# A change to a kernel

A Trainium2 kernel in Tile. Each change is traced through the code before it is run; then its result is given, and at the end why.

## The kernel

This version passes the check below. Parts that the changes do not touch are left out, as marked.

~~~python
import math
from contextlib import ExitStack, contextmanager
from types import SimpleNamespace
import concourse.bass as bass
import concourse.tile as tile
import ml_dtypes
import numpy as np
from concourse import mybir
from concourse._compat import with_exitstack
F32 = mybir.dt.float32
BF16 = mybir.dt.bfloat16
I32 = mybir.dt.int32
# ... lines 13 to 16 left out
DRAM = bass.MemoryType.DRAM
P = 128
B, L, D = 4, 512, 128
N = B * L
NC = N // P
EPS = 1e-5
NEG = -1e10
H, HD = 16, 8
# ... lines 25 to 27 left out
PARTS, FAR, SHIFT = 6, 6 * HD, 60
INNER, STATE, KCONV = 256, 16, 4
E0, FF0 = 8, 512
NF0 = FF0 // P
E1, FF1 = 4, 704
NF1 = (FF1 + P - 1) // P
SLOT = 256
TILES0, TILES1 = ((2 * N - e) // SLOT + e for e in (E0, E1))
E2, FF2 = 8, 64
E3, FF3 = 16, 256
CAP3 = math.ceil(1.25 * N / E3)
SLOTS = E3 * CAP3
NSC = SLOTS // P
_COLS = {}
_at = 0
for _name, _n in (
    ("in_b", 4), ("conv_w", 2 * KCONV), ("conv_b", 2), ("dt_b", 2), ("A_log", 2 * STATE), ("D", 2),
    ("B_b", 1), ("C_b", 1), ("b1_2", E2 // 2), ("b1_3", E3 * 2), ("b2_3", E3), ("q_b", 1), ("k_b", 1),
):
    _COLS[_name] = (_at, _n)
    _at += _n
NCOLS = _at
_ROWS = {n: i for i, n in enumerate(("out_b0", "b_proj1", "gamma1", "beta1", "gamma2", "beta2", "v_b3", "out_b3", "gate_b0"))}
_CST = {}
# ... lines 52 to 58 stand in the diff
NCST = _at
_RT = {}
_at = 0
for _name, _n in (("before", P), ("ones", P), ("tile", TILES0), ("full", N // SLOT), ("carry", E0 * NC), ("part", 1)):
    _RT[_name] = (_at, _n)
    _at += _n
NRT = _at
def _constants():
    f = np.float32
    c = np.zeros((P, NCST), f)
    def put(name, v):
        at, n = _CST[name]
        c[:, at : at + n] = v
    i = np.arange(P)
    put("ident", np.eye(P))
    rot = np.zeros((P, P))
    for d in range(0, P, 2):
        rot[d + 1, d] = -1.0
        rot[d, d + 1] = 1.0
    put("rot", rot)
    put("tri", i[None, :] < i[:, None])
    for name, e in (("tri8", 8), ("tri4", 4)):
# ... lines 81 to 87 stand in the diff
        ("full", SLOT * np.arange(N // SLOT)), ("carry", np.tile(np.arange(NC) > 0, E0)),
        ("part", i[:, None]),
    ):
        at, n = _RT[name]
        route[:, at : at + n] = v
    th = np.repeat(f(1000.0) ** (f(-2.0) * np.arange(1, HD // 2 + 1, dtype=f) / f(HD)), 2).astype(f)
    args = np.arange(1, L + 1, dtype=f)[:, None] * th[None, :]
    rope = np.stack([np.tile(fn(args.astype(np.float64)).T, (H, 1)) for fn in (np.cos, np.sin)], axis=1).astype(f)
    kb = np.zeros((P, L), f)
    qb = np.zeros((P, NG, 2, L), f)
    pos = np.arange(L)
# ... lines 99 to 108 left out
                for m in range(2):
                    slope = 0.5 ** (4 * g + 2 * m + j)
                    qb[r, g, m] = sign * slope * (pos // P - b) * P
                    qb[r + 1, g, m] = sign * slope * (pos % P)
                    qb[r + 2, g, m] = -sign * slope
    dist = -np.abs(i[:, None] - i[None, :])
    diag = dist[:, None, :] * (0.5 ** np.arange(H))[None, :, None]
    mask = np.where(i[None, :] <= i[:, None], 0.0, NEG)
    b = np.concatenate([np.eye(P)[:, None], mask[:, None], diag], axis=1).astype(ml_dtypes.bfloat16)
    sel2 = np.zeros((PARTS, E2, E2, FF2), f)
    sel2[:3] = np.eye(E2)[None, :, :, None]
# ... lines 120 to 125 stand in the diff
    out = {"x": a["L0_attn_x"].reshape(N, D)}
    def t(x):
        return np.ascontiguousarray(x)
    def chunked(x, n):
        return t(x.reshape(n, P, -1).transpose(1, 0, 2))
    cols = np.zeros((P, NCOLS), f)
    def put(name, v):
        at, n = _COLS[name]
        cols[: v.shape[0], at : at + n] = v.reshape(v.shape[0], n)
    put("in_b", chunked(a["L0_attn_in_proj_b"], 4))
    put("conv_w", chunked(a["L0_attn_conv_w"].reshape(INNER, KCONV), 2))
    put("conv_b", chunked(a["L0_attn_conv_b"], 2))
    put("dt_b", chunked(a["L0_attn_dt_b"], 2))
    alog = a["L0_attn_A_log"].reshape(2, 4, 4, 8, STATE)
    put("A_log", t(alog.transpose(4, 3, 0, 2, 1)).reshape(P, 2 * STATE))
    put("D", chunked(a["L0_attn_D"], 2))
    for name in ("B_b", "C_b"):
        put(name, np.repeat(a[f"L0_attn_{name}"], 8)[:, None])
    put("b1_2", chunked(a["L2_ffn_b1"].reshape(-1), E2 // 2))
    put("b1_3", chunked(a["L3_ffn_b1"].reshape(-1), E3 * 2))
    put("b2_3", a["L3_ffn_b2"].T)
    qkv3 = a["L3_attn_qkv_w"].reshape(H, 3, HD, D)
    b3 = a["L3_attn_qkv_b"].reshape(H, 3, HD)
    for name, k in (("q_b", 0), ("k_b", 1)):
        put(name, b3[:, k].reshape(P, 1))
    out["cols"] = cols
    rows = np.zeros((len(_ROWS), D), f)
    for name, v in (
        ("out_b0", a["L0_attn_out_b"]), ("b_proj1", a["L1_attn_b_proj"]), ("gamma1", a["L1_attn_ln_gamma"]),
        ("beta1", a["L1_attn_ln_beta"]), ("gamma2", a["L2_attn_ln_gamma"]), ("beta2", a["L2_attn_ln_beta"]),
        ("v_b3", b3[:, 2].reshape(-1)), ("out_b3", a["L3_attn_out_b"]), ("gate_b0", a["L0_ffn_gate_b"]),
    ):
        rows[_ROWS[name], : v.size] = v
    out["rows"] = rows.reshape(1, -1)
    gates = [a["L0_ffn_gate_w"], a["L1_ffn_gate_w"][:E1].T, a["L2_ffn_gate_w"], a["L3_ffn_Wg"]]
    out["gates"] = t(np.concatenate(gates, axis=1))
    out["m_in"] = t(a["L0_attn_in_proj_w"].T)
    out["m_dt"] = chunked(a["L0_attn_dt_w"].T, 2)
    bc = np.concatenate([np.repeat(a["L0_attn_B_w"], 8, axis=0), np.repeat(a["L0_attn_C_w"], 8, axis=0)])
    out["m_bc"] = chunked(bc.T, 2)
    out["m_out"] = chunked(a["L0_attn_out_w"].T, 2)
    def attn(i, q, k, v, o):
        out[f"a{i}_qk"] = t(np.stack([q.reshape(D, D).T, k.reshape(D, D).T], axis=1))
        out[f"a{i}_vo"] = t(np.stack([v, o], axis=1))
    w = a["L1_attn_w_qkv"].T.reshape(3, H, HD, D)
    attn(1, w[0], w[1], w[2].reshape(D, D).T, a["L1_attn_w_proj"])
    w = a["L2_attn_w_in"].reshape(3, H, HD, D)
    attn(2, w[0], w[1], w[2].reshape(D, D).T, a["L2_attn_w_out"].T)
    attn(3, qkv3[:, 0], qkv3[:, 1], qkv3[:, 2].reshape(D, D).T, a["L3_attn_out_w"].T)
    w2 = a["L0_ffn_w2"].reshape(E0, NF0, P, D).transpose(0, 2, 1, 3).reshape(E0, P, NF0 * D)
    b1 = a["L0_ffn_b1"].reshape(E0, NF0, P).transpose(0, 2, 1)
    out["f0_w"] = t(np.concatenate([a["L0_ffn_w1"], w2, b1], axis=2).reshape(E0 * P, -1))
    for i, w1, w2 in ((1, "w1", "w2"), (2, "w1", "w2"), (3, "W1", "W2")):
        out[f"f{i}_w1"], out[f"f{i}_w2"] = a[f"L{i}_ffn_{w1}"], a[f"L{i}_ffn_{w2}"]
    pad = NF1 * P - FF1
    w1, w3 = (np.pad(out.pop("f1_w1") if n == "w1" else a["L1_ffn_w3"], ((0, 0), (0, 0), (0, pad))) for n in ("w1", "w3"))
    w2 = np.pad(out.pop("f1_w2"), ((0, 0), (0, pad), (0, 0))).reshape(-1, NF1, P, D).transpose(0, 2, 1, 3)
    w13 = np.stack([w.reshape(-1, D, NF1, P) for w in (w1, w3)], axis=3)
    out["f1_w"] = t(np.concatenate([w13.reshape(-1, D, 2 * NF1 * P), w2.reshape(-1, P, NF1 * D)], axis=2).reshape(-1, 3 * NF1 * P))
    out["f0_b2"], out["f2_b2"] = a["L0_ffn_b2"], a["L2_ffn_b2"]
    return out
@with_exitstack
def kernel_body(ctx: ExitStack, tc: tile.TileContext, ap: dict):
    nc = tc.nc
    act, dve, pool, pe = nc.scalar, nc.vector, nc.gpsimd, nc.tensor
    cpool = ctx.enter_context(tc.tile_pool(name="const", bufs=1))
    keep = ctx.enter_context(tc.tile_pool(name="keep", bufs=1))
    small = ctx.enter_context(tc.tile_pool(name="small", bufs=2))
    dram = ctx.enter_context(tc.tile_pool(name="dram", bufs=1, space=DRAM))
    psum = {}
# ... lines 196 to 210 stand in the diff
    for i in range(4):
        nc.sync.dma_start(out=x[:, 4 * i : 4 * i + 4, :], in_=xv[:, 4 * i : 4 * i + 4, :])
    cst = cpool.tile([P, NCST], F32, name="cst")
    nc.sync.dma_start(out=cst, in_=ap["c_main"])
    cols = cpool.tile([P, NCOLS], F32, name="cols")
    nc.sync.dma_start(out=cols, in_=ap["cols"])
    rows = cpool.tile([P, len(_ROWS), D], F32, name="rows")
    nc.sync.dma_start(out=rows.rearrange("p r d -> p (r d)"), in_=ap["rows"].to_broadcast([P, len(_ROWS) * D]))
    gates = cpool.tile([P, E0 + E1 + E2 + E3], F32, name="gates")
    nc.sync.dma_start(out=gates, in_=ap["gates"])
    own_bf = cpool.tile([P, 2 + H, P], BF16, name="own_bf")
# ... lines 222 to 225 left out
    def const(name):
        at, n = _CST[name]
        return cst[:, at : at + n]
    def col(name, i=0):
        at, _ = _COLS[name]
        return cols[:, at + i : at + i + 1]
    def row(name, n=4):
        r = _ROWS[name]
        return rows[:, r : r + 1, :].to_broadcast([P, n, D])
    ident = const("ident")
    zero = cpool.tile([P, D], F32, name="zero")
    pool.memset(zero, 0.0)
    xs = dram.tile([TILES0 * SLOT, D], F32, name="xs")
    pool.dma_start(
        out=xs.rearrange("(p k) d -> p k d", p=P), in_=zero[:, None, :].to_broadcast([P, TILES0 * SLOT // P, D])
# ... lines 241 to 247 left out
    def norm_stats(src):
        st = small.tile([P, NC, 6], F32, tag="ln_st", name="ln_st")
        mv = small.tile([P, NC, 2], F32, tag="ln_mv", name="ln_mv")
        for c in range(NC):
            dve.bn_stats(out=st[:, c, :], in_=src[:, c, :])
            dve.bn_aggr(out=mv[:, c, :], in_=st[:, c, :])
# ... lines 254 to 256 left out
        act.activation(sd, mv[:, :, 1], AF.Sqrt, bias=eps)
# ... lines 258 to 265 left out
    def normalize(dst, src, stats=None, chunks=range(NC)):
        mv, r = stats or norm_stats(src)
        for c in chunks:
            dve.tensor_scalar(dst[:, c, :], src[:, c, :], mv[:, c, 0:1], r[:, c : c + 1], ALU.subtract, ALU.mult)
    def transpose_chunks(dst, src, n, first=0):
        for q in range(first // 4, n // 4):
            pt = bank("py" if q % 2 and n == NC else "bank")
            for i in range(4):
                pe.transpose(pt[:, i * P : (i + 1) * P], src[:, 4 * q + i, :], ident)
            (act.copy if q % 2 else dve.tensor_copy)(dst[:, q * 512 : (q + 1) * 512], pt)
# ... lines 276 to 280 left out
    class Places:
# ... lines 282 to 286 left out
        def add(self, key, stages, after=None, gap=1, first=False):
            self.chains.append([self.now, key, stages, after, gap, not first])
        def waits(self, *keys):
            return any(c[1] in keys for c in self.chains)
        def work(self):
            for c in sorted(self.chains, key=lambda c: (c[5], c[0])):
                if c[0] <= self.now and not self.waits(c[3]):
                    got = next(c[2], None)
# ... lines 295 to 301 left out
        def need(self, key):
            while self.waits(key):
                for c in list(self.chains):
                    if c[1] == key:
                        self.need(c[3])
                        for _ in c[2]:
                            pass
                        self.end(c)
        def aside(self):
            if self.beside:
                got = next(self.beside[0], 0)
                if got == 0:
                    self.beside.pop(0)
                    got = None
                self.needs = got
        def place(self, second=False):
            bank_left = True
            for job in sorted(self.jobs, key=lambda j: j[0]):
                if job[0] <= self.now and bank_left:
                    got = next(job[1], None)
# ... lines 322 to 335 left out
    places = Places()
    def rows_norm(dst, src):
        st = small.tile([P, 4, 6], F32, tag="r_st", name="r_st")
        mv = small.tile([P, 4, 2], F32, tag="r_mv", name="r_mv")
        for c in range(4):
            dve.bn_stats(out=st[:, c, :], in_=src[:, c, :])
            dve.bn_aggr(out=mv[:, c, :], in_=st[:, c, :])
# ... lines 343 to 346 left out
        act.activation(r, ve, AF.Ln)
        act.activation(r, r, AF.Exp, scale=-0.5)
# ... lines 349 to 372 left out
    def exp_shifted(lg, e):
        mx = small.tile([P, NC], F32, tag="g_mx", name="g_mx")
        dve.tensor_reduce(mx, lg, AX.X, ALU.max)
        ex = small.tile([P, NC, e], F32, tag=f"g_ex{e}", name=f"g_ex{e}", bufs=1)
# ... lines 377 to 379 left out
    def over_sum(dst, v, e, of=None):
# ... lines 381 to 384 left out
    def top2(v, e, scratch):
# ... lines 386 to 394 left out
        sel = small.tile([P, NC, e], F32, tag="t2_sel", name="t2_sel")
# ... lines 396 to 398 left out
    def weighted_bias(acc, cw, b2, e, fp):
# ... lines 400 to 409 left out
    def moe0_gate(xnT, scratch):
# ... lines 411 to 414 left out
        sel = top2(lg, E0, scratch)
        ex = exp_shifted(lg, E0)
        dve.tensor_tensor(ex, ex, sel, ALU.mult)
        cw = small.tile([P, NC, E0], F32, tag="cw", name="cw")
        over_sum(cw, ex, E0)
        yield sel, cw
    class Routed:
# ... lines 422 to 429 left out
        def route(self, sel, cw):
            rp, wp, ne, tiles = self.rp, self.wp, self.e, self.tiles
# ... lines 432 to 445 left out
            last = upto.rearrange("p (e c) -> p e c", e=ne)[:, :, NC - 1]
# ... lines 447 to 491 left out
            dve.tensor_scalar(et, et, float(P), table_of("part"), ALU.mult, ALU.add)
            same = wp.tile([P, tiles], F32, name="same")
# ... lines 494 to 499 left out
        def scatter(self, rows):
            for c in range(NC):
                for a in range(2):
                    pool.indirect_dma_start(
                        out=xs[:, :], out_offset=self.at(a, c), in_=rows[:, c, :], in_offset=None,
                        bounds_check=self.tiles * SLOT - 1, oob_is_err=False,
                    )
                    yield "free"
        def load(self, k):
            if k < self.tiles:
                pool.indirect_dma_start(
                    out=self.w[k % len(self.w)], out_offset=None, in_=self.weights,
                    in_offset=bass.IndirectOffsetOnAxis(ap=self.expert[:, k : k + 1], axis=0),
# ... lines 513 to 518 left out
        def turned(self, k, copy):
            pt = bank()
            for h in range(2):
                pe.transpose(pt[:, h * P : (h + 1) * P], self.x[k][:, h, :], ident)
            self.x[k] = self.fp.tile([P, SLOT], F32, tag="xT", name="xT", bufs=2)
            copy(self.x[k], pt[:, :SLOT])
        def output(self, k, at, nf):
            h, w = self.h.pop(k), self.w[k % len(self.w)]
            py = bank("py")
            for i in range(2):
                cs = slice(i * P, (i + 1) * P)
                for f in range(nf):
                    pe.matmul(py[:, cs], h[:, f, cs], w[:, at + f * P : at + (f + 1) * P], start=(f == 0), stop=(f == nf - 1))
            yt = self.fp.tile([P, 2 * D], F32, tag="yt", name="yt", bufs=2)
            act.copy(yt, py[:, : 2 * D])
# ... lines 534 to 557 left out
        def gather(self, to, a, c):
            pool.indirect_dma_start(
                out=to, out_offset=None, in_=self.ys[:, :], in_offset=self.at(a, c),
                bounds_check=self.tiles * SLOT - 1, oob_is_err=False,
            )
    class Routed0(Routed):
        def __init__(self, fp):
            super().__init__(0, E0, TILES0, FF0 + NF0 * D + NF0, 3, fp, fp)
            self.fp = fp
        def hidden(self, k):
            w = self.w[k % len(self.w)]
            h = self.h[k] = self.fp.tile([P, NF0, SLOT], F32, tag="h", name="h", bufs=2)
            for f in range(0, NF0, 2):
                ph = bank()
                for g in (f, f + 1):
                    pe.matmul(ph[:, (g - f) * SLOT : (g - f + 1) * SLOT], w[:, g * P : (g + 1) * P], self.x[k], start=True, stop=True)
                for g in (f, f + 1):
                    b1 = w[:, FF0 + NF0 * D + g : FF0 + NF0 * D + g + 1]
                    act.activation(h[:, g, :], ph[:, (g - f) * SLOT : (g - f + 1) * SLOT], AF.Gelu, bias=b1)
    class Routed1(Routed):
        def __init__(self, rp, wp, s, xnT, rows):
            super().__init__(1, E1, TILES1, 3 * NF1 * P, 3, rp, wp)
            self.s, self.xnT, self.rows = s, xnT, rows
        def stages(self):
            while not places.over.issuperset((0, b) for b in range(B)):
                yield "free"
            lg, pv = gate_logits(E0, E1, self.xnT)
            act.copy(lg, pv)
            for q in range(4):
                cs = slice(4 * q, 4 * q + 4)
                pool.tensor_copy(self.rows[:, cs, :], self.s[:, cs, :])
            yield "dve"
            ex = exp_shifted(lg, E1)
            yield "dve"
            over_sum(ex, ex, E1)
            yield "dve"
            sel = top2(ex, E1, lambda sh: self.wp.tile(sh, F32, tag="t2", name="t2", bufs=2))
            yield "dve"
            dve.tensor_tensor(ex, ex, sel, ALU.mult)
            cw = small.tile([P, NC, E1], F32, tag="cw", name="cw")
            over_sum(cw, ex, E1)
            yield "dve"
            yield from self.route(sel, cw)
            for got in self.scatter(self.rows):
                yield got
                yield got
            for k in range(2):
                self.load(k)
                yield "free"
        def run(self, fp):
            self.fp = fp
            w13 = lambda k: self.w[k % len(self.w)][:, : 2 * NF1 * P].rearrange("p (f m j) -> p f m j", m=2, j=P)
            self.load(2)
            self.turned(0, dve.tensor_copy)
            for k in range(TILES1):
                h = self.h[k] = fp.tile([P, NF1, SLOT], F32, tag="h", name="h", bufs=2)
                wk = w13(k)
                for f in range(0, NF1, 2):
# ... lines 616 to 621 left out
                    act.activation(h[:, f : f + 2, :], ph[:, :, :SLOT], AF.Silu)
                    table[0] = "silu"
                    dve.tensor_tensor(h[:, f : f + 2, :], h[:, f : f + 2, :], ph[:, :, SLOT:], ALU.mult)
                    if f == 0 and k:
                        self.output(k - 1, 2 * NF1 * P, NF1)
                        self.load(k + 2)
                    if f == 2 and k + 1 < TILES1:
                        self.turned(k + 1, dve.tensor_copy)
                    places.now += 1
                    places.place()
            self.output(TILES1 - 1, 2 * NF1 * P, NF1)
    def layer0(ctx0, mp, fp, s_out, acc, xnT):
        w_in = mp.tile([P, 2 * INNER], F32, name="w_in")
        nc.sync.dma_start(out=w_in, in_=ap["m_in"])
        w_bc = mp.tile([P, 2, 2 * P], F32, name="w_bc")
        nc.sync.dma_start(out=w_bc, in_=ap["m_bc"])
        w_dt = mp.tile([P, 2, INNER], F32, name="w_dt")
        nc.sync.dma_start(out=w_dt, in_=ap["m_dt"])
        w_out = mp.tile([P, 2, D], F32, name="w_out")
# ... lines 641 to 651 stand in the diff
        def project_in(b):
            ts = slice(b * L, (b + 1) * L)
            t = batch[b]
            t["xc"] = mp.tile([P, 2, L], F32, tag="xc", name="xc", bufs=2)
            t["sz"] = mp.tile([P, 2, L], F32, tag="sz", name="sz", bufs=2)
            for o in range(2):
                px = bank()
# ... lines 659 to 673 stand in the diff
                pe.matmul(pz, w_in[:, zo : zo + P], xnT[:, ts], start=True, stop=True)
                act.activation(t["sz"][:, o, :], pz, AF.Silu, bias=col("in_b", 2 + o))
        def step_size(b, o):
            t = batch[b]
# ... lines 678 to 737 stand in the diff
            hc = st[n]["hc"] = sp.tile([P, L], F32, tag="hc", name="hc", bufs=6)
            pool.tensor_tensor(hc, h, batch[tiles[n][0]]["C"], ALU.mult)
        def sum_states(k):
            b, o, m, _ = tiles[4 * k]
# ... lines 742 to 757 stand in the diff
                cs = slice(i * P, (i + 1) * P)
                for o in range(2):
                    pe.matmul(po[:, cs], batch[b][f"yz{o}"][:, cs], w_out[:, o, :], start=(o == 0), stop=(o == 1))
            return lambda: dve.tensor_tensor(
# ... lines 762 to 769 stand in the diff
        def exp_ln():
            act.preload_act_table_set("natural_log_exp_and_others")
# ... lines 772 to 786 stand in the diff
        def turns(*bs):
            for b in bs:
                places.add((0, b), turn(b, s_out, acc, xnT), after=("y0", b))
        engines = {mybir.EngineType.PE, mybir.EngineType.Activation, mybir.EngineType.DVE, mybir.EngineType.Pool}
        with tc.manual_schedule(engines=engines | {mybir.EngineType.SP}):
            exp_ln()
            act.activation(A, cols[:, at : at + n], AF.Exp)
            stats = norm_stats(x)
            dve.tensor_scalar(A, A, -1.0, None, ALU.mult)
# ... lines 796 to 847 stand in the diff
                if n == DONE:
                    for k in range(B):
                        places.add(("y0", k), ex.results(k, acc, room, True), after=("y0", k - 1))
                    turns(0, 1)
                if r == 10 and b:
# ... lines 853 to 861 stand in the diff
                    sum_states(n // 4 - 1)
                while later.get(n):
                    fn, args = later[n].pop(0)
                    fn(*args)
                for _ in range(2):
                    places.work()
            sum_states(last // 4 - 1)
            while any(later.values()):
                now += 1
                while later.get(now):
                    fn, args = later[now].pop(0)
                    fn(*args)
            back(B - 1)()
            for k in range(B):
# ... lines 876 to 878 left out
    def attention(i, hp, lp, xnT, pads, vaug, s_io, done=lambda b: None):
        wqk = hp.tile([P, 2, P], F32, tag="wqk", name="wqk", bufs=2)
        nc.sync.dma_start(out=wqk, in_=ap[f"a{i}_qk"])
        wvo = hp.tile([P, 2, D], F32, tag="wvo", name="wvo", bufs=2)
# ... lines 883 to 889 left out
        if i == 3:
            qbs = hp.tile([P, 1], F32, name="qbs")
            dve.tensor_scalar(qbs, col("q_b"), QSCALE, None, ALU.mult)
        dense = {}
        groups = [(b, g) for b in range(B) for g in range(NG)]
        last = len(groups)
        st = [{} for _ in groups]
        outs = {}
        def pair(lhs, rhs, n, m, blk, lo, hi, rows, own):
            ps = wide()
            cs = slice(blk * P, (blk + 1) * P)
            for j in range(2):
                r = slice(64 * j, 64 * j + rows)
# ... lines 903 to 911 left out
        def values(b):
            vt = vaug[b % 2]
            pv = bank()
            for c in range(4):
                cs = slice(b * L + c * P, b * L + (c + 1) * P)
                pe.matmul(pv[:, c * P : (c + 1) * P], xnT[:, cs], wvo[:, 0, :], start=True, stop=True)
            if i == 3:
                vb = hp.tile([P, 4, D], F32, tag="room", name="room", bufs=2)
# ... lines 920 to 923 left out
            act.copy(vt[:, :, :, :HD], vsrc)
        def split(t, d, b):
            alone = i == 1 and b == 0
            tt = dve.tensor_tensor if alone else pool.tensor_tensor
            cp = dve.tensor_copy if i == 2 else act.copy
            cp(d[:, :, 0, :], t)
            tt(t, t, d[:, :, 0, :], ALU.subtract)
            yield
            cp(d[:, :, 1, :], t)
            tt(d[:, 0, 2, :], t[:, 0, :], d[:, 0, 1, :], ALU.subtract)
            tt(d[:, 1, 3, :], t[:, 1, :], d[:, 1, 1, :], ALU.subtract)
            cp(d[:, 0, 3:5, :], d[:, 0, 0:1, :].to_broadcast([P, 2, L]))
            cp(d[:, 1, 2:6:3, :], d[:, 1, 0:1, :].to_broadcast([P, 2, L]))
# ... lines 937 to 940 left out
        def project(b):
            places.need((i - 1, b))
            ts = slice(b * L, (b + 1) * L)
            w = wide()
            for m in range(2):
                pe.matmul(w[:, m, :], wqk[:, m, :], xnT[:, ts], start=True, stop=True)
            t = hp.tile([P, 2, L], F32, tag="qk", name="qk")
            if i == 3:
                act.activation(t[:, 0, :], w[:, 0, :], AF.Identity, bias=qbs, scale=QSCALE)
                act.activation(t[:, 1, :], w[:, 1, :], AF.Identity, bias=col("k_b"))
            else:
                act.activation(t[:, 0, :], w[:, 0, :], AF.Identity, scale=QSCALE)
                act.copy(t[:, 1, :], w[:, 1, :])
# ... lines 954 to 957 left out
            if i == 2:
                cos, sin = (rope[:, m : m + 1, :].to_broadcast([P, 2, L]) for m in range(2))
# ... lines 960 to 962 left out
                for m in range(2):
                    pe.matmul(w[:, m, :], const("rot"), t[:, m, :], start=True, stop=True)
# ... lines 965 to 969 left out
            parts.insert(0, (t, hp.tile([P, 2, PARTS, L], BF16, tag="parts", name="parts")))
            dense[b] = {}
            for kk, (_, d) in zip((("q", "k"), ("qr", "kr")), parts):
                dense[b].update({k: d[:, m].rearrange("p s t -> p (s t)") for m, k in enumerate(kk)})
            splits = [split(t, d, b) for t, d in parts]
            for _ in range(3):
                for sp in splits:
                    next(sp)
                yield 0
        def spread(n):
            b, g = groups[n]
            for kind in kinds:
# ... lines 982 to 985 left out
                st[n][kind] = pad
        def first_pass(n, qc, m):
            s = st[n]
            hi = (qc + 1) * P if causal else L
            ps = pair(s["q"], s["k"], n, m, qc, 0, hi, SHIFT if i == 3 else FAR, i != 2)
            if i == 2:
# ... lines 992 to 994 left out
                act.activation(e, ps, AF.Exp)
                dve.tensor_reduce(s["den"][:, qc, 2 * m : 2 * m + 2], e, AX.X, ALU.add)
            else:
                if qc == 0 and m == 0:
                    s["nm"] = hp.tile([P, 4, 4], F32, tag="nm", name="nm", bufs=2)
                dve.tensor_reduce(s["nm"][:, qc, 2 * m : 2 * m + 2], ps[:, :, :hi], AX.X, ALU.max, negate=True)
        def shift(n):
# ... lines 1002 to 1011 left out
            rows = hp.tile([12, L], BF16, tag="rows", name="rows", bufs=2)
# ... lines 1013 to 1024 left out
                s[kc] = hp.tile([P, 4, L], F32, tag="at", name="at", bufs=3)
# ... lines 1026 to 1139 left out
        act.activation(e, e, AF.Exp, scale=-1.0)
        act.activation(e, e, AF.Ln, bias=1.0)
        act.activation(e, e, AF.Exp, scale=-1.0)
# ... lines 1143 to 1157 left out
    def moe2(fp, xnT, acc, done):
        w1 = fp.tile([P, E2, FF2], F32, name="w1")
# ... lines 1160 to 1162 left out
        b2 = fp.tile([PARTS * E2, D], BF16, name="b2")
# ... lines 1164 to 1167 left out
        part = fp.tile([PARTS * E2, D], BF16, name="part")
# ... lines 1169 to 1174 left out
        while not places.over.issuperset((1, b) for b in range(B)):
# ... lines 1176 to 1179 left out
        ex = exp_shifted(lg, E2)
# ... lines 1181 to 1185 left out
        sel = top2(ex, E2, lambda sh: halves.pop())
# ... lines 1187 to 1190 left out
        cw = small.tile([P, NC, E2], F32, tag="cw", name="cw")
# ... lines 1192 to 1200 left out
        for tb in range(4):
            ts = slice(tb * L, (tb + 1) * L)
            pt = psum["one"].tile([P, 2 * L], BF16, tag="bank", name="bank", bufs=psum["bufs"]["bank"])
            rows = PARTS * E2
# ... lines 1205 to 1226 left out
            for i in range(4):
                cs = slice(i * P, (i + 1) * P)
                py = bank()
# ... lines 1230 to 1236 left out
    def moe3(rp, xn, xnT, y, done):
        while not places.over.issuperset((2, b) for b in range(B)):
# ... lines 1239 to 1250 left out
        ex = exp_shifted(lg, E3)
# ... lines 1252 to 1256 left out
        dve.tensor_tensor(ex, ex, const("iota")[:, None, :].to_broadcast([P, NC, E3]), ALU.mult)
# ... lines 1258 to 1260 left out
        pt = bank()
        pe.transpose(pt[: 2 * NC, :P], ve.rearrange("p a c -> p (a c)"), ident)
        veT = rp.tile([2 * NC, P], F32, name="veT")
        act.copy(veT, pt[: 2 * NC, :P])
        ved = dram.tile([2 * NC, P], F32, name="ved")
        nc.sync.dma_start(out=ved, in_=veT)
        vr, er = (rp.tile([P, SLOTS], F32, tag="long", name="long", bufs=2)[:, :N] for _ in range(2))
        flat = ved.rearrange("(a c) p -> a (c p)", a=2)
        nc.sync.dma_start(out=vr, in_=flat[0:1, :].to_broadcast([P, N]))
        nc.sync.dma_start(out=er, in_=flat[1:2, :].to_broadcast([P, N]))
        for _ in range(4):
# ... lines 1272 to 1276 left out
        same = rp.tile([P, N], BF16, name="same")
        for c in range(NC):
# ... lines 1279 to 1291 left out
            dve.scalar_tensor_tensor(
                tie, tie, 1.0, const("tri"), ALU.mult, ALU.mult, accum_out=rk[:, c, 2:3]
# ... lines 1294 to 1302 left out
        slot = rp.tile([P, NC], I32, name="slot")
        dve.tensor_copy(slot, sf)
        yield "free"
        def at_slot(c):
            return bass.IndirectOffsetOnAxis(ap=slot[:, c : c + 1], axis=0)
# ... lines 1308 to 1314 left out
        def load(e):
            if e < E3:
                w1 = rp.tile([P, FF3], F32, tag="w1", name="w1", bufs=2)
                nc.sync.dma_start(out=w1, in_=ap["f3_w1"][e])
                w2 = rp.tile([P, 2, D], F32, tag="w2", name="w2", bufs=3)
                nc.sync.dma_start(out=w2, in_=ap["f3_w2"][e].rearrange("(f p) d -> p f d", p=P))
                w[e] = (w1, w2)
        load(0)
        for _ in range(4):
# ... lines 1324 to 1333 left out
        for q in range(NSC // 4):
            pt = bank()
            for i in range(4):
                pe.transpose(pt[:, i * P : (i + 1) * P], pieces[q][:, i, :], ident)
# ... lines 1338 to 1344 left out
        def hidden(e):
            load(e + 1)
            ph = bank()
            pv = ph[:, : 2 * CAP3].rearrange("p (f s) -> p f s", f=2)
            es = slice(e * CAP3, (e + 1) * CAP3)
# ... lines 1350 to 1352 left out
            for f in range(2):
                act.activation(xb[:, f, :], pv[:, f, :], AF.Identity, bias=col("b1_3", 2 * e + f))
# ... lines 1355 to 1363 left out
        def gate(e):
            xb, u = hid[e]
            dve.scalar_tensor_tensor(xb, u, 1.0, xb, ALU.add, ALU.mult)
        def output(e):
            xb, _ = hid.pop(e)
            py = bank()
            for f in range(2):
                pe.matmul(py[:, :CAP3], w[e][1][:, f, :], xb[:, f, :], start=(f == 0), stop=(f == 1))
            dve.tensor_scalar(oT[:, e * CAP3 : (e + 1) * CAP3], py[:, :CAP3], 0.5, col("b2_3", e), ALU.mult, ALU.add)
        for e in range(E3 + 2):
            if e < E3:
                hidden(e)
            if 1 <= e <= E3:
                squash(e - 1)
                gate(e - 1)
            if e >= 2:
                output(e - 2)
            yield
        for q in range(NSC // 4):
            pt = bank()
            for i in range(4):
                pe.transpose(pt[:, i * P : (i + 1) * P], oT[:, q * 512 + i * P : q * 512 + (i + 1) * P], ident)
            og = rp.tile([P, 4, D], F32, tag="og", name="og", bufs=2)
            dve.tensor_copy(og.rearrange("p c d -> p (c d)"), pt)
            nc.sync.dma_start(out=obuf.rearrange("(c p) d -> p c d", p=P)[:, 4 * q : 4 * q + 4, :], in_=og)
            yield
        for c in range(NC):
            pool.indirect_dma_start(
                out=y[:, c, :], out_offset=None, in_=obuf[:, :], in_offset=at_slot(c),
                bounds_check=SLOTS - 1, oob_is_err=False,
            )
            if c % 4 == 3:
                done(c // 4)
# ... lines 1397 to 1407 stand in the diff
        pads = {k: blocks(hp, k) for k in ("q", "k")}
        for t in (*vaug, *(t for g in pads["q"] for t in g)):
            pool.memset(t, 0.0)
        for g in pads["k"]:
            for t in g:
                nc.sync.dma_start(out=t, in_=ap["c_kb"])
        for t in vaug:
            pool.memset(t[:, :, :, SUM : SUM + 1], 1.0)
        def room():
            return hp.tile([P, 4, D], F32, tag="room", name="room", bufs=2)
# ... lines 1418 to 1428 left out
        with ExitStack() as to3, tc.manual_schedule(engines=engines):
            rp = to3.enter_context(tc.tile_pool(name="route1", bufs=1))
            with tc.tile_pool(name="moe1w", bufs=1) as wp:
                routed = Routed1(rp, wp, s, xnT, acc)
                experts_done = []
                def end1(b):
                    places.add(("post", b), post_rows(1, s, b))
                    if experts_done:
                        places.add((1, b), turn(b, s, acc, xnT), after=("post", b))
                a1 = attention(1, hp, None, xnT, pads, vaug, s, end1)
                for _ in a1.first:
                    pass
# ... lines 1441 to 1449 left out
                with tc.tile_pool(name="moe1", bufs=1) as fp:
                    routed.run(fp)
            experts_done.append(True)
            use_exp()
            lp = to3.enter_context(tc.tile_pool(name="attn2", bufs=1))
            fp = to3.enter_context(tc.tile_pool(name="moe2", bufs=1))
            pads.update({k: blocks(lp, k) for k in ("qr", "kr")})
            def turn2(b):
                yield from post_rows(2, s, b)
                yield from turn(b, s, acc, xnT)
            def end2(b):
                places.add((2, b), turn2(b), after=("y2", b), gap=int(b < B - 1))
            done2 = both(end2)
            a2 = attention(2, hp, lp, xnT, pads, vaug, s, done2)
            for b in range(B):
                places.add(("y", b), routed.results(b, acc, room), after=("y", b - 2))
            for b in range(2):
                places.need(("post", b))
                places.add((1, b), turn(b, s, acc, xnT), after=("y", b), first=b == 0)
            def experts2(b):
                places.add(("y2", b), silu(b, acc, room()))
                done2(b)
            others = moe2(fp, xnT, acc, experts2)
            next(others)
            for k in range(PAUSE, a1.steps):
                a1.step(k)
                if k == a1.steps - 15:
                    places.add("first2", a2.first, after=(1, 0), gap=0, first=True)
# ... lines 1478 to 1482 left out
            done3 = both(lambda b: end_layer3(b, s, acc))
            a3 = attention(3, hp, None, xnT, pads, vaug, s, done3)
            for k in range(a2.steps):
# ... lines 1486 to 1488 left out
                if k == a2.steps - 12:
                    places.add("first3", a3.first, after=(2, 0), gap=0, first=True)
# ... lines 1491 to 1499 left out
            with tc.tile_pool(name="moe3", bufs=1) as rp:
                places.beside.append(moe3(rp, s, xnT, acc, done3))
# ... lines 1502 to 1509 left out
def kernel(**inputs):
    import concourse.bacc as bacc
    from concourse.bass_utils import run_bass_kernel_spmd
    arrays = _layout({k: np.asarray(v) for k, v in inputs.items()}) | _constants()
# ... lines 1514 to 1523 left out
    return r.results[0]["out_dram"].reshape(B, L, D)
~~~

## The check

Each version is built for the chip and then run in the instruction-level simulator with its race detector on. The run must end, and the outputs must be finite and agree with the reference within bounds. A version can fail by a data race, a semaphore race, a deadlock, NaN or inf, wrong values, a read of memory that it has not written, or a refusal by the build. The simulator fills memory that was never written with NaN and refuses most reads of bytes that still belong to an earlier tile. Tile gives a tile its slot at its first write; tiles of one tag take their slots in the order in which the code first writes them, while other ready work may be reordered; a deadlock over slots is found when the kernel is built.

## Change 1, to the kernel above

~~~diff
--- before.py
+++ after.py
@@ -52,7 +52,7 @@
 _at = 0
 for _name, _n in (
     ("ident", P), ("rot", P), ("tri", P), ("tri8", 64), ("tri4", 16),
-    ("iota", E3), ("ysel", P),
+    ("iota", E3),
 ):
     _CST[_name] = (_at, _n)
     _at += _n
@@ -81,7 +81,10 @@
         k = np.arange(e)
         put(name, (k[None, :] < k[:, None]).reshape(1, -1))
     put("iota", np.arange(E3)[None, :] - E3)
-    put("ysel", (np.arange(32)[None, None, :] == 8 * np.arange(4)[None, :, None] + i[:, None, None] % 8).reshape(P, P))
+    m8 = 8 * np.arange(4)
+    ysel = np.arange(32)[None, None, :] == m8[None, :, None] + i[:, None, None] % 8
+    onto = i[:, None, None] % 32 == m8[None, :, None] + i[None, None, :] % 8
+    scan = np.concatenate([ysel.reshape(P, P), onto.reshape(P, 4 * P)], axis=1).astype(f)
     route = np.zeros((P, NRT), f)
     for name, v in (
         ("before", i[:, None] < i[None, :]), ("ones", 1.0), ("tile", np.arange(TILES0)),
@@ -120,6 +123,7 @@
     pick2 = np.repeat(np.eye(3, dtype=f)[[0, 1, 0, 2, 1, 0]], E2, axis=0)
     bf = ml_dtypes.bfloat16
     return {"c_main": c, "c_rope": rope, "c_kb": kb.astype(bf), "c_qb": qb.astype(bf), "c_own": b, "c_pick2": pick2, "c_route": route,
+            "c_scan": scan,
             "c_sel2": sel2.reshape(PARTS * E2, E2 // 2, P).astype(bf)}
 def _layout(a):
     f = np.float32
@@ -196,15 +200,15 @@
     def wide():
         return psum["wide"].tile([P, 2, 512], F32, tag="wide", name="wide")
     def bank(tag="bank"):
-        tag = tag if psum["split"] else "bank"
+        tag = tag if tag in psum["bufs"] else "bank"
         return psum["one"].tile([P, 512], F32, tag=tag, name=tag, bufs=psum["bufs"].get(tag, 2))
     @contextmanager
-    def banks(name, wides, split=False, **bufs):
+    def banks(name, wides, **bufs):
         with ExitStack() as st:
             if wides:
                 psum["wide"] = st.enter_context(tc.tile_pool(name=f"{name}w", bufs=wides, space=PSUM))
             psum["one"] = st.enter_context(tc.tile_pool(name=f"{name}o", bufs=2, space=PSUM))
-            psum.update(split=split, bufs=bufs)
+            psum.update(bufs=bufs)
             yield
     x = keep.tile([P, NC, D], F32, name="x")
     xv = ap["x"].rearrange("(c p) d -> p c d", p=P)
@@ -641,11 +645,19 @@
         nc.sync.dma_start(out=w_out, in_=ap["m_out"])
         b2 = fp.tile([E0, D], F32, name="b2", bufs=1)
         nc.sync.dma_start(out=b2, in_=ap["f0_b2"])
-        ddd = dram.tile([B, 2, P, 2 * L], F32, name="ddd")
+        dxd = dram.tile([B, 2, P, L], F32, name="dxd")
         xpad = [mp.tile([P, L + KCONV - 1], F32, name=f"xpad{o}") for o in range(2)]
         for t in xpad:
             pool.memset(t[:, : KCONV - 1], 0.0)
-        ysel = const("ysel").rearrange("p (m r) -> p m r", r=32)
+        sums = mp.tile([P, 5 * P], F32, name="sums")
+        nc.sync.dma_start(out=sums, in_=ap["c_scan"])
+        ysel = sums[:, :P].rearrange("p (m r) -> p m r", r=32)
+        onto = sums[:, P:].rearrange("p (m r) -> p m r", r=P)
+        diag = mp.tile([P, 2, KCONV + 1, P], F32, name="diag")
+        for o in range(2):
+            for k in range(KCONV):
+                pool.tensor_scalar(diag[:, o, k, :], ident, col("conv_w", o * KCONV + k), None, ALU.mult)
+            pool.tensor_scalar(diag[:, o, KCONV, :], ident, col("D", o), None, ALU.mult)
         at, n = _COLS["A_log"]
         A = mp.tile([P, n], F32, name="A")
         batch = [{} for _ in range(B)]
@@ -659,15 +671,15 @@
                 pe.matmul(px, w_in[:, o * P : (o + 1) * P], xnT[:, ts], start=True, stop=True)
                 act.activation(xpad[o][:, KCONV - 1 :], px, AF.Identity, bias=col("in_b", o))
         def convolve(b, o):
-            xo = batch[b]["xc"][:, o, :]
-            dve.tensor_scalar(xo, xpad[o][:, :L], col("conv_w", o * KCONV), col("conv_b", o), ALU.mult, ALU.add)
-            for k in range(1, KCONV):
-                dve.scalar_tensor_tensor(xo, xpad[o][:, k : k + L], col("conv_w", o * KCONV + k), xo, ALU.mult, ALU.add)
+            pc = bank()
+            for k in range(KCONV):
+                pe.matmul(pc, diag[:, o, k, :], xpad[o][:, k : k + L], start=k == 0, stop=k == KCONV - 1)
+            return pc
         def silus(b):
             ts = slice(b * L, (b + 1) * L)
             t = batch[b]
             for o in range(2):
-                act.activation(t["xc"][:, o, :], t["xc"][:, o, :], AF.Silu)
+                act.activation(t["xc"][:, o, :], convolve(b, o), AF.Silu, bias=col("conv_b", o))
             for o in range(2):
                 pz = bank()
                 zo = (2 + o) * P
@@ -678,60 +690,67 @@
             pd = bank()
             for k in range(2):
                 pe.matmul(pd, w_dt[:, k, o * P : (o + 1) * P], t["xc"][:, k, :], start=(k == 0), stop=(k == 1))
-            dd = mp.tile([P, 2, L], F32, tag="dd", name="dd")
             u = mp.tile([P, L], F32, tag="u", name="u")
             act.activation(u, pd, AF.Identity, bias=col("dt_b", o))
             ee = mp.tile([P, L], F32, tag="ee", name="ee")
             act.activation(ee, u, AF.Abs)
             act.activation(ee, ee, AF.Exp, scale=-1.0)
+            w1 = mp.tile([P, L], F32, tag="w1", name="w1")
+            act.activation(w1, ee, AF.Identity, bias=1.0)
             ll = mp.tile([P, L], F32, tag="ll", name="ll")
-            act.activation(ll, ee, AF.Ln, bias=1.0)
+            act.activation(ll, w1, AF.Ln)
             yield
-            w1 = mp.tile([P, L], F32, tag="w1", name="w1")
-            dve.tensor_scalar(w1, ee, 1.0, -1.0, ALU.add, ALU.add)
+            dve.scalar_tensor_tensor(w1, w1, 1.0, ee, ALU.subtract, ALU.subtract)
             yield
-            pool.tensor_tensor(w1, ee, w1, ALU.subtract)
-            pool.tensor_tensor(ll, ll, w1, ALU.add)
+            pool.tensor_tensor(ll, ll, w1, ALU.subtract)
             yield
-            dve.scalar_tensor_tensor(dd[:, 0, :], u, 0.0, ll, ALU.max, ALU.add)
+            dt = t[f"dt{o}"] = mp.tile([P, L], F32, tag="dt", name="dt", bufs=2)
+            dve.scalar_tensor_tensor(dt, u, 0.0, ll, ALU.max, ALU.add)
             yield
-            pool.tensor_tensor(dd[:, 1, :], dd[:, 0, :], t["xc"][:, o, :], ALU.mult)
-            pool.dma_start(out=ddd[b, o], in_=dd.rearrange("p a t -> p (a t)"))
+            dx = mp.tile([P, L], F32, tag="dx", name="dx")
+            pool.tensor_tensor(dx, dt, t["xc"][:, o, :], ALU.mult)
+            pool.dma_start(out=dxd[b, o], in_=dx)
             yield
-        def project_c(b):
+        def project_bc(b, m, name):
             t = batch[b]
             pc = bank()
             for k in range(2):
-                pe.matmul(pc, w_bc[:, k, P:], t["xc"][:, k, :], start=(k == 0), stop=(k == 1))
-            t["C"] = mp.tile([P, L], F32, tag="C", name="C", bufs=2)
-            act.activation(t["C"], pc, AF.Identity, bias=col("C_b"))
+                pe.matmul(pc, w_bc[:, k, m * P : (m + 1) * P], t["xc"][:, k, :], start=(k == 0), stop=(k == 1))
+            t[name] = mp.tile([P, L], F32, tag=name, name=name, bufs=1 + (name == "C"))
+            act.activation(t[name], pc, AF.Identity, bias=col(f"{name}_b"))
         def inputs(b):
             t = batch[b]
-            t["B"] = bank("B")
-            for k in range(2):
-                pe.matmul(t["B"], w_bc[:, k, :P], t["xc"][:, k, :], start=(k == 0), stop=(k == 1))
-            act.activation(t["B"], t["B"], AF.Identity, bias=col("B_b"))
+            t["Bp"] = bank("B")
+            act.copy(t["Bp"], t["B"])
         tiles = [(b, o, m, q) for b in range(B) for o in range(2) for m in range(4) for q in range(4)]
         st = [{} for _ in tiles]
         last = len(tiles)
-        def fetch(n, part, bufs):
+        def fetch(n):
             if n < last:
                 b, o, m, q = tiles[n]
-                r = st[n][part] = sp.tile([P, L], F32, tag=f"rep{part}", name=f"rep{part}", bufs=bufs)
+                r = st[n]["dx"] = sp.tile([P, L], F32, tag="dx", name="dx", bufs=AHEAD + 1)
                 d0 = 32 * q + 8 * m
-                rows8 = ddd[b, o, d0 : d0 + 8, part * L : (part + 1) * L]
-                nc.sync.dma_start(out=r, in_=rows8[None, :, :].to_broadcast([STATE, 8, L]))
+                nc.sync.dma_start(out=r, in_=dxd[b, o, d0 : d0 + 8, :][None, :, :].to_broadcast([STATE, 8, L]))
+        def decays(n):
+            if n < last:
+                for k in (n, n + 1):
+                    b, o, m, q = tiles[k]
+                    r = st[k]["dt"] = bank("rep")
+                    qs = slice(32 * q, 32 * q + 32)
+                    pe.matmul(r, onto[qs, m, :], batch[b][f"dt{o}"][qs, :], start=True, stop=True)
+                for k in (n, n + 1):
+                    decay(k)
         def decay(n):
             if n < last:
-                dA = st[n]["dA"] = sp.tile([P, L], F32, tag="dA", name="dA", bufs=LEAD + 2)
+                dA = st[n]["dA"] = sp.tile([P, L], F32, tag="dA", name="dA", bufs=LEAD + 3)
                 c = n % 32
-                act.activation(dA, st[n][0], AF.Exp, scale=A[:, c : c + 1])
+                act.activation(dA, st[n].pop("dt"), AF.Exp, scale=A[:, c : c + 1])
         def drive(n):
             if n < last:
                 if n % 32 == 0:
                     inputs(n // 32)
                 dBx = st[n]["dBx"] = bank("dBx")
-                dve.tensor_tensor(dBx, batch[tiles[n][0]]["B"], st[n][1], ALU.mult)
+                dve.tensor_tensor(dBx, batch[tiles[n][0]]["Bp"], st[n]["dx"], ALU.mult)
         def scan(n):
             h = sp.tile([P, L], F32, tag="hs", name="hs", bufs=2)
             dve.tensor_tensor_scan(h, st[n]["dA"], st[n]["dBx"], 0.0, ALU.mult, ALU.add)
@@ -742,16 +761,16 @@
             t = batch[b]
             if m == 0:
                 t["y"] = bank("y")
+                pe.matmul(t["y"], diag[:, o, KCONV, :], t["xc"][:, o, :], start=True, stop=False)
             for q in range(4):
-                pe.matmul(t["y"][32 * q : 32 * q + 32, :], ysel[:, m, :], st[4 * k + q]["hc"], start=m == 0, stop=m == 3)
+                pe.matmul(t["y"][32 * q : 32 * q + 32, :], ysel[:, m, :], st[4 * k + q]["hc"], start=False, stop=m == 3)
                 st[4 * k + q].clear()
             if m == 3:
                 after(2, gated, b, o)
         def gated(b, o):
             t = batch[b]
             yz = t[f"yz{o}"] = mp.tile([P, L], F32, tag=f"yz{o}", name=f"yz{o}")
-            dve.scalar_tensor_tensor(yz, t["xc"][:, o, :], col("D", o), t["y"], ALU.mult, ALU.add)
-            pool.tensor_tensor(yz, yz, t["sz"][:, o, :], ALU.mult)
+            dve.tensor_tensor(yz, t["y"], t["sz"][:, o, :], ALU.mult)
         def back(b):
             po = bank()
             for i in range(4):
@@ -762,8 +781,8 @@
                 s_out[:, 4 * b : 4 * b + 4, :], po.rearrange("p (c d) -> p c d", d=D), row("out_b0"), ALU.add
             )
         LEAD, AHEAD = 5, 4
-        FIRST = 46
-        DONE = FIRST + (TILES0 + 1) // 2 * 5 + 2
+        FIRST = 32
+        DONE = FIRST + (TILES0 + 1) // 2 * 6 - 1
         later, now = {}, 0
         def after(steps, fn, *args):
             later.setdefault(now + steps, []).append((fn, args))
@@ -772,15 +791,15 @@
             table[0] = "exp"
         def in_stages(b, o):
             stages = step_size(b, o)
-            for k in range(5):
+            for k in (0, 2, 3, 4, 5):
                 after(k, next, stages)
         def experts(k):
             pair = [n for n in (k, k + 1) if n < TILES0]
             for n in pair:
                 after(0, ex.turned, n, act.copy)
                 after(1, ex.hidden, n)
-                after(2 + n - k, ex.output, n, FF0, NF0)
-                after(1 + 2 * (n - k), ex.load, n + 2)
+                after(3 + n - k, ex.output, n, FF0, NF0)
+                after(1 + 3 * (n - k), ex.load, n + 2)
             after(1, exp_ln)
         def room():
             return fp.tile([P, 4, D], F32, tag="room", name="room", bufs=2)
@@ -796,52 +815,51 @@
             normalize(s_out, x, stats, range(4))
             transpose_chunks(xnT, s_out, 4)
             project_in(0)
-            normalize(s_out, x, stats, range(4, NC))
-            convolve(0, 0)
-            transpose_chunks(xnT, s_out, NC, 4)
-            convolve(0, 1)
-            sp = ctx0.enter_context(tc.tile_pool(name="scan", bufs=1))
             silus(0)
             exp_ln()
+            normalize(s_out, x, stats, range(4, NC))
+            transpose_chunks(xnT, s_out, NC, 4)
+            sp = ctx0.enter_context(tc.tile_pool(name="scan", bufs=1))
             for _ in step_size(0, 0):
                 pass
-            project_c(0)
+            for m, name in enumerate("BC"):
+                project_bc(0, m, name)
             ex = Routed0(fp)
             gate = moe0_gate(xnT, lambda sh: fp.tile(sh, F32, tag="h", name="t2", bufs=2))
             next(gate)
-            for n in range(LEAD + AHEAD):
-                fetch(n, 0, AHEAD)
-                if n == LEAD - 1:
-                    sel, cw = next(gate)
-                if n >= AHEAD - 1:
-                    decay(n - AHEAD + 1)
-                if n < AHEAD:
-                    fetch(n, 1, AHEAD + 1)
-            places.add("route", (1 for _ in ex.route(sel, cw)))
-            places.add("rows", ex.scatter(s_out), after="route")
+            for n in range(AHEAD):
+                fetch(n)
+            for n in range(0, LEAD + 1, 2):
+                decays(n)
+            inputs(0)
+            sel, cw = next(gate)
+            for _ in ex.route(sel, cw):
+                pass
+            rows = ex.scatter(s_out)
+            for _ in range(4):
+                next(rows)
+            places.add("rows", rows)
             drive(0)
             for n in range(last):
                 now = n
                 b, r = divmod(n, 32)
                 if n == 0:
                     in_stages(0, 1)
-                    after(2, weighted_bias, acc, cw, b2, E0, fp)
+                    after(4, weighted_bias, acc, cw, b2, E0, fp)
                 if b + 1 < B:
-                    if r == 4:
+                    if r == 6:
                         after(0, project_in, b + 1)
-                        after(2, convolve, b + 1, 0)
-                        after(4, convolve, b + 1, 1)
-                    if r in (11, 15):
-                        in_stages(b + 1, (r - 11) // 4)
-                    if r == 19:
-                        after(0, project_c, b + 1)
+                    if r in (11, 24):
+                        in_stages(b + 1, (r - 11) // 13)
+                    if r in (19, 21):
+                        after(0, project_bc, b + 1, (r - 19) // 2, "BC"[(r - 19) // 2])
                 places.now += 1
                 if n == FIRST - 3:
                     places.need("rows")
                     for k in range(2):
                         ex.load(k)
-                if n >= FIRST and (n - FIRST) % 5 == 0 and (n - FIRST) // 5 * 2 < TILES0:
-                    experts((n - FIRST) // 5 * 2)
+                if n >= FIRST and (n - FIRST) % 6 == 0 and (n - FIRST) // 6 * 2 < TILES0:
+                    experts((n - FIRST) // 6 * 2)
                 if r == 9 and b + 1 < B:
                     after(0, silus, b + 1)
                     after(0, exp_ln)
@@ -853,9 +871,9 @@
                     after(0, lambda b: after(3, back(b)), b - 1)
                     if b - 1 == 2:
                         after(6, turns, 2)
-                fetch(n + LEAD + AHEAD, 0, AHEAD)
-                fetch(n + AHEAD, 1, AHEAD + 1)
-                decay(n + LEAD + 1)
+                fetch(n + AHEAD)
+                if n % 2 == 0:
+                    decays(n + LEAD + 1)
                 drive(n + 1)
                 scan(n)
                 if n % 4 == 1 and n > 3:
@@ -1397,11 +1415,11 @@
     s = keep.tile([P, NC, D], F32, name="s")
     acc = keep.tile([P, NC, D], F32, name="acc")
     xnT = keep.tile([P, N], F32, name="xnT")
-    with banks("l0", 0, True, bank=3, py=1, dBx=2, B=1, y=1):
+    with banks("l0", 0, bank=2, rep=2, dBx=2, B=1, y=1):
         with tc.tile_pool(name="moe0", bufs=2) as fp, tc.tile_pool(name="mamba", bufs=1) as mp:
             with ExitStack() as ctx0:
                 layer0(ctx0, mp, fp, s, acc, xnT)
-    with banks("l1", 3, True, bank=1, py=1), tc.tile_pool(name="heads", bufs=1) as hp:
+    with banks("l1", 3, bank=1, py=1), tc.tile_pool(name="heads", bufs=1) as hp:
         vaug = [hp.tile([P, 4, H, 32], F32, name=f"vaug{n}") for n in range(2)]
         def blocks(p, kind):
             return [[p.tile([P, L], BF16, name=f"{kind}{g}{m}") for m in range(2)] for g in range(NG)]
~~~

### Trace

1. Hunks in order.
 - `_CST` loses `ysel`. `_constants` builds `ysel`, `onto` and `c_scan`.
 - `bank` picks its tag by `tag in psum["bufs"]`, and `banks` loses `split`.
 - `ddd` [.., 2L] becomes `dxd` [B,2,P,L]. New tiles in `mp`: `sums` [P,640] and `diag` [P,2,5,P].
 - The convolution moves to PE. `step_size` is reordered, with new tags `dt` (2) and `dx` (1).
 - `project_c` becomes `project_bc`. `inputs` copies B into PSUM.
 - `fetch` loses its part, and `decays` takes dt through PE into `rep` banks. `dA` goes to 8 slots.
 - `sum_states` adds D·xc on PE, and `gated` shrinks.
 - Step numbers for experts, stages and projections move. The route now runs before the loop.
 - Layer 0 PSUM tags become bank 2, rep 2, dBx 2, B 1, y 1.

2. Constants. `ysel` is 128 columns and `onto` is 4·128 = 512, so 640 in all, matching `sums` [P, 5 * P]. `sums[:, P:]` with r=P gives m=4. `onto[p,m,r]` is 1 where p%32 = 8m + r%8. For partitions 32q..32q+31, output row r = 8s+j receives dt[32q+8m+j]. `fetch` puts row d0+j, with d0 = 32q+8m, at partition 8s+j. The layouts agree. The lines that declare inputs are left out.

3. PSUM total: 2+2+2+1+1 = 8 banks, exactly full. `bank("py")` in layer 0 now falls to tag `bank`. The second phase is 3 wides of 2 banks plus 2, also 8. Any other call of `banks` is in left-out lines.

4. Can two `bank` slots deadlock? `back(b)` writes `po`, read three steps later by the lambda. For b=0 that is n=42 and n=45. Between them, `pd` at n=43 and two `turned` tiles at n=44 need banks. Each is read by an ACT instruction written immediately after its PE writes, so one spare slot serves them in turn. At n=45 the lambda was entered at 42, ahead of the `hidden` calls that `experts` enters at 44. Even if PE had to wait for `po`, DVE already has decays up to six tiles ahead, enough to reach the lambda. No cycle appears.

5. Convolution. `xpad` has L+3 columns; k=3 reads 3..514, the last valid column. The first three are zeroed by the Pool memset. Diagonal weights give conv_w·xpad per channel, and the SiLU adds conv_b. `project_in(b+1)` rewrites `xpad` at r=6, `silus(b+1)` reads at r=9, and `silus(b)` was long before. `xc` is first written by the SiLU, before any reader.

6. `step_size`. w1 = fl(1+ee), ll = Ln(w1), then w1 becomes (w1−1)−ee and ll−w1 equals ll + (ee−(w1−1)). That is the old correction with its sign folded. The in-place DVE write of w1 follows ACT's read through a tracked tile. Five `next` calls at offsets 0,2,3,4,5 run all five sections.

7. Lifetime of `dt`, two slots, with s=2b+o. s=0 is read last by `decays(14)` at n=8. s=2 starts at n=11 and writes dt at 15; its first use is `decays(32)` at n=26. s=1 is read last by `decays(30)` at n=24; s=3 starts at 24 and writes at 28, first used at n=42. s=1 itself is written at n=4, used at n=10. For `dxd`, s=1 is stored at n=5 and `fetch(16)` comes at n=12; s=2 is stored at 16, fetched at 28. All writes precede their reads, and Tile tracks the DRAM tile.

8. `decays`. The prologue makes dA 0..5, and n=0 adds 6 and 7: eight tiles in eight slots. At n=2, tiles 8 and 9 need 0 and 1, both scanned. At n=120 it makes 126 and 127; at n=122 the guard stops it. `rep` holds a pair, each freed by its Exp. Are the operands legal? Both start at partition 32q, q up to 3, and the Trainium skill's tensor engine page admits 0/32/64/96. The PSUM page warns that different row tiles must not write one bank together; here the two matmuls of a pair use two tiles, hence two banks, and reuse waits for ACT's read.

9. `fetch` has 5 slots. Tiles 0..3 come first, n=0 fetches 4, and n=1 fetches 5 after `drive(0)`. This closes by count.

10. `inputs(0)` is called in the prologue, and `drive(0)` calls it again because 0 % 32 == 0. Does the second `bank("B")` hang with one slot? The first tile has one accessor, the ACT copy, and nobody reads it, so it is released once that copy ends. The second copy rewrites the same bytes from the same engine and becomes `t["Bp"]`, the tile the drives read. This is redundant only. For b+1, B is projected at r=19 and copied at r=31, after `drive` of tile 32b+31 at r=30. C follows at r=21.

11. `y` accumulation. The D matmul writes all 128 partitions with `start=True`; the quadrant matmuls use `start=False`. The Trainium skill's PSUM page says a `first_mm` write clears the bank's bits on the quadrants written and sets those of its columns, so each later write adds. No other start touches that bank. The previous `y` is read by `gated` two steps after m==3, and the next m==0 comes at four. `gated` has one PSUM input and writes SBUF; `drive` also has a single PSUM input.

12. `xc` and `sz`, two slots each: (b−1)'s last D matmul is at local step 21 and its last `gated` at 32b+3, both before the r=9 writes of b+1.

13. Experts. Pairs start at n=32,38,...,98. `load(k+3)` at +4 takes weight slot k%3, whose `output(k)` ran at +3; `load(k+2)` at +1 takes the slot of k−1, finished at the previous +4. The last output (22) is at 101, and DONE = 32+72−1 = 103. `h` has two slots, freed at +3 and +4, needed again at +7. `need("rows")` at 29 drains the scatter before the loads. The GELU steps 33+6j miss the silus at 41 and 73.

14. Names. `rows` becomes local to `layer0`, while `row()` reads the outer one, so biases are unaffected.

15. Space. `sums` +2560, `diag` +5120, dt/dx +2048, dA +2048, B +2048, replicas −8192, const −512: about +5120 bytes per partition. The full total cannot be formed because route and weight tiles are left out.

16. Weighing. No certain fault appears. The riskiest new access is the quadrant accumulation onto the full-width D matmul, closed by `start=True, stop=False` over all partitions. The residual risks are the unseen SBUF total and the held `po` with two banks. The forecast is that the check will pass.

Verdict before the run: it passes the check (chance of passing: 80 in 100).

### Result

The version passed the check.

## Why change 1 passed

A near version deadlocked:

~~~text
DeadlockException: Deadlock detected!
Tile C_902 (needed by I-903, InstActivation from kernel.py::720) is waiting for a slot of tag 'C' (without tag= or offset=, a tile's tag is its name) of pool 'mamba' (bufs=1); all of that tag's slots are held by C_281.
Tile rep_939 (needed by I-940, InstMatmult from kernel.py::740) is waiting for a slot of tag 'rep' (without tag= or offset=, a tile's tag is its name) of pool 'l0o' (bufs=2); all of that tag's slots are held by rep_909, rep_911.
[cut]
~~~

From that version to this one:

~~~diff
--- before.py
+++ after.py
@@ -717,5 +717,5 @@
             for k in range(2):
                 pe.matmul(pc, w_bc[:, k, m * P : (m + 1) * P], t["xc"][:, k, :], start=(k == 0), stop=(k == 1))
-            t[name] = mp.tile([P, L], F32, tag=name, name=name)
+            t[name] = mp.tile([P, L], F32, tag=name, name=name, bufs=1 + (name == "C"))
             act.activation(t[name], pc, AF.Identity, bias=col(f"{name}_b"))
         def inputs(b):
~~~

C is the tile at risk. `project_bc` writes C of batch b+1 at r == 21, while `pool.tensor_tensor(hc, h, batch[tiles[n][0]]["C"], ALU.mult)` still reads C of batch b through tile 31. By then the decays reach only tile 27; those of 28 to 31 are written at r == 22 and r == 24, later on the same in-order ACT queue.

With one C slot, the activation that first writes the new C waits for those hc reads. They need scans, which need exactly those later Exps. The near version's message shows this: C_902, needed by I-903, an InstActivation, waits on C_281. rep_939 waits on rep_909 and rep_911, whose Exps are likely those of tiles 28 and 29, behind I-903.

`bufs=1 + (name == "C")` breaks the cycle. The new C takes the other slot, and C of batch b+2, written at 32b+53, reuses one last read for tile 32b+31. B needs only one slot: `act.copy(t["Bp"], t["B"])` is its last reader, an ACT instruction written before the next B. The rule, a slot is not handed on until its readers finish, comes from the message; the order comes from the code, where `tc.manual_schedule` lists Activation.

On a chip. No chip run of this version is shown, and a pass in the simulator leaves that open.

The trace in hindsight. The forecast was right, but no step tested the place that could most easily deadlock. Step 10 came nearest: it placed C "at r=21" and never counted C's slots against hc reads that run to tile 31. Step 8 had the decay counts from which the cycle follows, yet applied them only to dA and rep. Steps 13 and 15 recount correctly: 23 tiles, DONE 103, about +5120 bytes. The pass settles for the checker the two doubts left in step 16, the SBUF total and `po` held with two `bank` slots. Steps 2, 3 and 15 named left-out lines and did not guess at them.

To carry over. When a per-batch tile is written ahead in a manually ordered queue, find its predecessor's last reader; if that reader depends on instructions later in the writer's own queue, one slot deadlocks in that order; here a second cured it.
